# A change to a kernel

A Trainium2 kernel in raw Bass. Each change is traced through the code before it is run; then its result is given, and at the end why.

## The inputs

From the reference program:

~~~python
kernel_name = 'mk_early_fusion_d1_tok_img768_r4_d27c3e'
~~~

The reference program's inputs, by name, type and shape:

~~~text
x: float32 [32, 3, 224, 224]
txt: float32 [32, 128, 192]
L0_tok_W: float32 [192, 768]
L0_tok_b: float32 [192]
L0_attn_Wq: float32 [192, 192]
L0_attn_Wk: float32 [192, 192]
L0_attn_Wv: float32 [192, 192]
L0_ffn_norm1_w: float32 [192]
L0_ffn_norm1_b: float32 [192]
L0_ffn_qkv_w: float32 [576, 192]
L0_ffn_qkv_b: float32 [576]
L0_ffn_proj_w: float32 [192, 192]
L0_ffn_proj_b: float32 [192]
L0_ffn_norm2_w: float32 [192]
L0_ffn_norm2_b: float32 [192]
L0_ffn_w_gate: float32 [192, 8]
L0_ffn_W1: float32 [8, 192, 768]
L0_ffn_b1: float32 [8, 768]
L0_ffn_W2: float32 [8, 768, 192]
L0_ffn_b2: float32 [8, 192]
~~~

## The kernel

This version passes the check below. Parts that the changes do not touch are left out, as marked.

~~~python
from contextlib import ExitStack
import concourse.bass as bass
from concourse import mybir
ALU = mybir.AluOpType
ACT = mybir.ActivationFunctionType
F32 = mybir.dt.float32
F16 = mybir.dt.float16
BF16 = mybir.dt.bfloat16
U32 = mybir.dt.uint32
I32 = mybir.dt.int32
AX = mybir.AxisListType
B, CH, IMG, PATCH = 32, 3, 224, 16
D, HID, E, HEADS = 192, 768, 8, 12
HD = D // HEADS
GRID = IMG // PATCH
NPATCH = GRID * GRID
NTEXT = 128
T = NPATCH + NTEXT
TP = 108
NT = T // TP
PT1 = NPATCH - TP
KA, KB = 128, D - 128
RH = D // 2
NC = HID // 128
NG3 = HEADS // 4
IMROWS = CH * PATCH
BIG = 32768.0
WSC = 64.0
EPS = 1e-5
SCALE1 = float(D) ** -0.5
SCALE2 = float(HD) ** -0.5
GR = 16
NG = B // GR
TILE = 256
NTL = (T * 2 * GR + E * (TILE - 1)) // TILE
PER_TURN = NTL // GR
# ... lines 37 to 43 stand in the diff
C_ID, C_M64, C_MQ = 0, 128, 129
C_EPS, C_POW, C_REV = 130, 133, 139
C_COS = C_REV + NT * E
C_SIN = C_COS + 2 * T
C_MASK = C_SIN + 2 * T
C_U = C_MASK + TP
C_BASE = C_U + TP
C_BT = C_BASE + NG * E
C_J = C_BT + NG * E
C_I = C_J + NJ
C_LE = C_I + NTL
C_TOK = C_LE + E * E
C_N = C_TOK + NT
XIN = 6 * 16
FRONT_STEPS, BACK_STEPS = 6, 17
FRONT = dict(
    xin=XIN, text=32,
    emb=1, tr1=1, qk1=2, v1=1, s1=1, p1t=1, pv1=1, tr2=1, qk2=3, v2=1,
    tr1h=2, v1e=1, e1=2, p1e=1, tr2h=2, qkh=3, v2e=1,
    he=1, var0=1, n0=1, tr1l=1, rm=2, m1=2, rcp=1, h1=1, var1=1, n1=1, xf=1, tr2l=1, qkl=3, fstep=FRONT_STEPS,
    eps0=1, is0=1, rs=2, eps1=3, is1=1, hb=1)
BACK = dict(
    keep=16, s=18, mt=3, st=18, pv=3, pj=1, tr3=1, gate=1, pos=1,
    nm=3, ex=18, xm=1, xh=1, th=1,
    mx=18, sums=3, inv=3, no=3, x1=1, cx=1, ch=1, var3=1, n3=1, logit=1, hot=1, tin=1, gt2=1, pos2=1, bstep=BACK_STEPS,
    rr=1, eps3=1, is3=1, xl=1, scat=96)
EXPERT = dict(
    rows0=16, rows1=16, rows2=16, up0=16, up1=16, up2=16, down0=32, down1=32, down2=32, gm=PER_TURN, gs=PER_TURN, gb=PER_TURN, ad0=32, ad1=32, ad2=32,
    x_full=PER_TURN, w1=3 * PER_TURN, o_full=PER_TURN, x_evac=PER_TURN, gelu=3 * PER_TURN, y_done=PER_TURN)
PER = FRONT | BACK | EXPERT
FROM_ZERO = ("scat", "ad0", "ad1", "ad2")
AHEAD = dict(
    SP=("xin", "text", "keep", "rows0", "rows1", "rows2", "up0", "up1", "up2", "down0", "down1", "down2"),
    PE=("emb", "tr1", "qk1", "v1", "s1", "p1t", "pv1", "tr2", "qk2", "v2", "s", "mt", "st", "pv", "pj", "tr3", "gate",
        "pos", "x_full", "w1", "o_full"),
    ACT=("tr1h", "v1e", "e1", "p1e", "tr2h", "qkh", "v2e", "nm", "ex", "xm", "xh", "th", "x_evac", "gelu"),
    DVE=("he", "var0", "n0", "tr1l", "rm", "m1", "rcp", "h1", "var1", "n1", "xf", "tr2l", "qkl", "fstep", "mx", "sums",
         "inv", "no", "x1", "var3", "n3", "logit", "hot", "tin", "gt2", "pos2", "bstep", "y_done", "gs", "gm"),
# ... lines 82 to 197 left out
            for k in range(2 * E):
                out.insert(3 * k + 2, ("stage", k))
        return out
def freed_by(turn, step):
    out = []
    for bank in turn.plan.banks[step]:
        users = [s for s in turn.plan.schedule if bank in turn.plan.banks.get(s, ())]
        here = users.index(step)
        before = [(s, 0) for s in users[:here][::-1]] + [(s, 1) for s in users[here:][::-1]]
        for s, ago in before:
            item = turn.of(s)
            if item is None:
                continue
            name = FREED[s[0]]
            out.append((name, item - ago, PER[name] if name in SINGLE else nth(s) + 1))
            break
    return out
def left_by(turn):
    out = []
    for bank in range(8):
        users = [s for s in turn.plan.schedule if bank in turn.plan.banks.get(s, ()) and turn.of(s) is not None]
        if users:
            name = FREED[users[-1][0]]
            out.append((name, turn.of(users[-1]), PER[name] if name in SINGLE else nth(users[-1]) + 1))
    return out
def build_program(nc, x, txt, tok_w, tok_b, wq, wk, wv, n1w, n1b, qkv_w, qkv_b, proj_w, proj_b, n2w, n2b,
                  w_gate, w1, b1, w2, b2, const, xbuf, w1p, qbd, out):
    with ExitStack() as ctx:
        def sb(name, shape, dt):
            return ctx.enter_context(nc.sbuf_tensor(name, shape, dt))
        def sem(name):
            return ctx.enter_context(nc.semaphore(name))
        tokW = sb("tokW", [128, PATCH // 2, D], F32)
        attWa = sb("attWa", [128, 2, 3 * D], F16)
        attWb = sb("attWb", [128, 2, 3 * D], F16)
        qkvWa = sb("qkvWa", [128, 2, 6 * 128 + D], F16)
        qkvWb = sb("qkvWb", [128, 2, 6 * 128 + D], F16)
# ... lines 235 to 241 stand in the diff
        qmb = sb("qmb", [128, 3], F32)
        cst = sb("cst", [128, C_N], F32)
        ident = cst[:, C_ID:C_ID + 128]
        m64, mq = (cst[:, c:c + 1] for c in (C_M64, C_MQ))
        rev = cst[0:TP, C_REV:C_REV + NT * E].rearrange("p (t e) -> p t e", t=NT)
        id16 = sb("id16", [128, 128], F16)
        idb = sb("idb", [TP, TP], BF16)
        maskb = sb("maskb", [TP, TP], BF16)
        U16 = sb("U16", [TP, TP], F16)
        ones16 = sb("ones16", [TP, TP], F16)
        big16 = sb("big16", [128, TP], F16)
        ximg = sb("ximg", [128, GRID * IMG], F32)
        H = sb("H", [TP, NT, D], F32)
        Nrm = sb("Nrm", [TP, NT, D], F32)
        XT = sb("XT", [128, 3, T], F16)
        trm = sb("trm", [128, T], F16)
        tmp = sb("tmp", [RH, 2, 2, 2, T], F32)
        V1 = sb("V1", [TP, NT, D], F32)
        P1 = sb("P1", [TP, NT, T], F32)
        P1T = sb("P1T", [TP, 2, T], F32)
        st6f = sb("st6f", [TP, NT, 6], F32)
        mvf = sb("mvf", [TP, NT, 2], F32)
        vef = sb("vef", [TP, 2, NT], F32)
        rsf = sb("rsf", [TP, 2, NT], F32)
        nm1 = sb("nm1", [TP, 3, NT], F32)
        qm = sb("qm", [128, 3, T], F16)
        QA = sb("QA", [128, 3, T], F16)
        KH = sb("KH", [128, 3, T], F16)
        KL = sb("KL", [128, 3, T], F16)
        Vp = sb("Vp", [TP, NT, HEADS, 32], F32)
        HB = sb("HB", [TP, NT, D], F32)
        XB = sb("XB", [TP, NT, D], F32)
        XC = sb("XC", [TP, NT, D], F32)
        HC = sb("HC", [TP, NT, D], F32)
        X1 = sb("X1", [TP, NT, D], F32)
        NB = sb("NB", [TP, NT, D], F32)
        MX = sb("MX", [TP, NT, NG3, 128], F32)
# ... lines 279 to 303 left out
        WF1 = sb("WF1", [128, 3, W1ROW], F32)
        WB1 = WF1[:, :, 0:2 * HID].bitcast(F16)
        WB2 = sb("WB2", [128, 3, NC, D], F32)
        B2t = sb("B2t", [128, 3, D], F32)
        XtR = sb("XtR", [128, 3, 2, XROW], F32)
        Xt = XtR[:, :, :, 0:D].bitcast(F16)
        grow = sb("grow", [128, 3, 2], F32)
# ... lines 311 to 313 left out
        big = sb("big", [128, 3 * NC * TILE + 6 * D], F32)
        hid = big[:, 0:3 * NC * TILE].rearrange("p (r c t) -> p r c t", r=3, c=NC)
        Yt = big[:, 3 * NC * TILE:].rearrange("p (r s d) -> p r s d", r=3, s=2)
# ... lines 317 to 343 left out
        gate_ready, b1_add, b1_out = (sem(n) for n in ("gate_ready", "b1_add", "b1_out"))
        w1_out = [sem(f"w1_out{i}") for i in range(3)]
# ... lines 346 to 390 left out
        def w1_rows(e, part_):
            return WB1[:, e % 3, 2 * HID * part_:2 * HID * (part_ + 1)].rearrange("p (s n) -> p s n", s=2)
        for e in range(E):
            stages.append((w1[e], None, HID, w1_rows(e, 0), 0, "w1"))
            stages.append((w1[e], 64, HID, w1_rows(e, 1), 1, "w1"))
# ... lines 396 to 412 left out
            return w[:, sel, 384 * i:384 * i + 384].rearrange("p (h a d) -> p h a d", h=HEADS, a=2)
        for part_, dst, c in (("a", qkvWa, 0), ("b", qkvWb, 1)):
            for i in range(2):
                preps.append(("qkv" + part_, i, 128, D, twice(dst, 0, i), twice(dst, 1, i), nw[:, c:c + 1]))
            preps.append(("qkv" + part_, 2, 128, D, dst[:, 0, 768:], dst[:, 1, 768:], nw[:, c:c + 1]))
        for half in range(2):
            preps.append(("proj", half, 128, 288, projW[:, :, 96 * half:96 * half + 96], None, 1.0))
        def prep_view(i):
            kind, at, rows, cols, hi, lo, scale = preps[i]
            v = PS[i % 3][0:rows, 0, 0:cols]
            if kind == "tok":
                v = v.rearrange("p (w n) -> p w n", w=2)
            if kind == "proj":
                v = v.rearrange("p (g n) -> p g n", g=3)
            if kind[:3] == "qkv" and at < 2:
                v = v.rearrange("p (h a d) -> p h a d", h=HEADS, a=1).to_broadcast([128, HEADS, 2, HD])
            return v, hi, lo, scale
        N_C = [0]
        block = ctx.enter_context(nc.Block())
        @block.sync
        def _(sp):
            def const_in(dst, src):
                sp.dma_start(dst, src, allow_slow_non_contiguous=True).then_inc(c_in, 16)
                N_C[0] += 16
            def stage(i):
                src, rows, cols, dst, c0, pick = stages[i]
                if i >= 4:
                    if stages[i - 4][5] == "gate":
                        sp.wait_ge(stg_hi, i - 3)
                    else:
                        sp.wait_ge(stg_lo, low_upto(i - 3))
                if i >= ATT + 4:
                    sp.wait_ge(stg_mm, (i - 4 - ATT) // 2 + 1)
                s = slot[i % 4]
                if rows is None:
                    sp.dma_start(s[:, 0:cols], src[0:128, :]).then_inc(stg_in[i % 4], 32)
                else:
                    for r in range(2):
# ... lines 451 to 457 stand in the diff
                rows = x[number(b)].rearrange("c (h r) w -> c r h w", r=PATCH)
                for odd in range(2):
                    for c in range(CH):
                        p = IMROWS * odd + PATCH * c
                        sp.dma_start(ximg[p:p + PATCH, :].rearrange("r (h w) -> r h w", h=GRID)[:, :, 0:IMG - odd],
                                     rows[c, :, :, odd:IMG]).then_inc(S["xin"], 16)
            def text(b):
                sp.wait_ge(S["xf"], due("xf", b - 1, 1))
                apart(sp)
                sp.wait_ge(S["n1"], due("n1", b - 1, 1))
                apart(sp)
                sp.wait_ge(S["hb"], due("hb", b - 1, 1))
                apart(sp)
                sp.dma_start(H[PT1:TP, 1, :], txt[number(b), 0:TP - PT1, :]).then_inc(S["text"], 16)
                sp.dma_start(H[:, 2, :], txt[number(b), TP - PT1:NTEXT, :]).then_inc(S["text"], 16)
            def keep(b):
                sp.wait_ge(S["rr"], due("rr", b, 1))
                apart(sp)
                sp.dma_start(out[number(b)].rearrange("(t p) d -> p t d", p=TP), R[:, :, :]).then_inc(S["keep"], 16)
            def load_rows(m, i):
                sp.wait_ge(S["x_full"], due("x_full", m - 1, i + 1))
                apart(sp)
                sp.wait_ge(S["gm"], due("gm", m - 1, i + 1))
                apart(sp)
                row = sp.value_load(tab[0:1, 1, bass.ds(local(m, i), 1)], min_val=0, max_val=TRASH)
                sp.dma_start(XtR[:, i, :, :], xbuf[bass.ds(row, TILE), :].rearrange("(s p) n -> p s n", p=128)
                             ).then_inc(S[f"rows{i}"], 16)
            def load_up(m, i):
                sp.wait_ge(S["gelu"], due("gelu", m - 1, 3 * i + 3))
                apart(sp)
# ... lines 488 to 494 stand in the diff
                apart(sp)
                sp.wait_ge(S["gb"], due("gb", m - 1, i + 1))
                apart(sp)
                e = sp.value_load(tab[0:1, 0, bass.ds(local(m, i), 1)], min_val=0, max_val=E - 1)
                sp.dma_start(WB2[:, i, :, :], w2[bass.ds(e, 1), :, :].rearrange("a (c p) n -> p (a c) n", p=128)
                             ).then_inc(S[f"down{i}"], 16)
                sp.dma_start(B2t[:, i, :], b2[bass.ds(e, 1), :].to_broadcast([128, D])).then_inc(S[f"down{i}"], 16)
            def pads(g):
                sp.wait_ge(tab_set, g + 1)
                sp.wait_ge(S["scat"], due("scat", GR * (g + 1) - 1, 96))
                apart(sp)
                sp.wait_ge(S["keep"], due("keep", GR * (g + 1) - 1, 16))
                apart(sp)
                for e in range(E):
                    row = sp.value_load(tpad[0:1, e:e + 1], min_val=0, max_val=TRASH - TILE)
                    sp.dma_start(xbuf[bass.ds(row, TILE), :].rearrange("(s p) n -> p s n", p=128),
                                 zrow[:, :, :].to_broadcast([128, 2, XROW])).then_inc(pad_out, 16)
                sp.wait_ge(pad_out, 16 * (E * (g + 1) + 1))
            def run(turn, begin=None):
                plan[0] = turn.plan
                for step in turn.steps():
                    item = turn.of(step)
                    if step[0] == "stage":
                        if step[1] + 2 < 2 * E:
                            stage(EARLY + step[1] + 2)
                        if step[1] % 2 == 1 and step[1] >= 3:
                            expert_out(step[1] // 2 - 1)
                    elif step[0] == "xin":
                        if not (isinstance(item, int) and item == B - 1):
                            image(item + 1)
                        if begin is not None:
                            pads(begin)
                            for i in range(PER_TURN):
                                load_rows(GR * begin, i)
                                load_up(GR * begin, i)
                                load_down(GR * begin, i)
                    elif step[0] == "text":
                        text(item)
# ... lines 533 to 539 left out
                        load_down(item + 1, step[1])
            one_ahead(sp, "SP")
            sp.dma_start(cst[:, :], const).then_inc(k_in, 16)
            sp.wait_ge(pad_set, 1)
            sp.dma_start(tokS, tok_w.rearrange("(a p) n -> p a n", p=96)).then_inc(big_in, 16)
            sp.dma_start(qkvS, qkv_w.rearrange("(a p) n -> p a n", p=96)).then_inc(big_in, 16)
            for a in range(2):
                for g in range(NG3):
                    sp.dma_start(projS[:, a, g, :].rearrange("p (j r) -> p j r", r=32)[:, :, 0:HD],
                                 proj_w[96 * a:96 * a + 96, 64 * g:64 * g + 64].rearrange("p (j r) -> p j r", r=HD)
                                 ).then_inc(big_in, 16)
            image(0)
            sp.dma_start(nrow, n1b.rearrange("(a n) -> a n", a=1).to_broadcast([96, D])).then_inc(n_in, 16)
            sp.dma_start(sred[:, 0:6], qkv_b.rearrange("(a p) -> p a", p=96), allow_slow_non_contiguous=True).then_inc(n_in, 16)
            sp.dma_start(sred[:, 6:8], proj_b.rearrange("(a p) -> p a", p=96), allow_slow_non_contiguous=True).then_inc(n_in, 16)
            for c, v in ((0, n1w), (2, n2w), (4, n2b)):
                const_in(nw[:, c:c + 1], v[0:128].rearrange("(p a) -> p a", a=1))
                for r in range(2):
                    const_in(nw[64 * r:64 * r + 64, c + 1:c + 2], v[128:D].rearrange("(p a) -> p a", a=1))
            const_in(tokb[:, :], tok_b.rearrange("(a n) -> a n", a=1).to_broadcast([TP, D]))
            for i in range(4):
                stage(i)
            for e in range(E):
                const_in(b1s[:, e, 0:NC], b1[e].rearrange("(c p) -> p c", p=128))
            sp.wait_ge(qb_ready, 1)
            sp.dma_start(qbd.rearrange("(a p) -> p a", p=96), sred[:, 0:6], allow_slow_non_contiguous=True).then_inc(qb_out, 16)
            sp.wait_ge(qb_out, 16)
            sp.dma_start(vrow, qbd[2 * D:].rearrange("(a n) -> a n", a=1).to_broadcast([96, D])).then_inc(vr_in, 16)
            for j in range(4):
                for a in range(2):
                    sp.dma_start(qkb[32 * j + HD * a:32 * j + HD * a + HD, :],
                                 qbd[0:2 * D].rearrange("(i j d) -> j d i", j=4, d=HD)[j],
                                 allow_slow_non_contiguous=True).then_inc(qb_in, 16)
            for i in range(4, EARLY + 2):
                stage(i)
            sp.wait_ge(zero_set, 2)
            sp.dma_start(xbuf[TRASH:TRASH + TILE, :].rearrange("(s p) n -> p s n", p=128),
                         zrow[:, :, :].to_broadcast([128, 2, XROW])).then_inc(pad_out, 16)
# ... lines 578 to 590 stand in the diff
            run(Turn(BOTH, B - 1, B - 2, B - 3, B - 1 - LAG))
            run(Turn(BOTH, None, B - 1, B - 2, B - LAG))
            run(Turn(BOTH, None, None, B - 1, B + 1 - LAG))
            pads(1)
            for m in range(B + 2 - LAG, GR):
                run(Turn(TILES, None, None, None, m))
            with sp.Fori(GR, B - 1) as b:
                run(Turn(TILES, None, None, None, Batch(b)))
            run(Turn(TILES, None, None, None, B - 1, last=True))
            sp.wait_ge(S["keep"], due("keep", B - 1, 16))
        @block.gpsimd
        def _(pool):
            nc.gpsimd.memset(big[0:96, 2688:3456], 0.0).then_inc(pad_set, 1)
            nc.gpsimd.memset(Vp[:, :, :, :], 1.0).then_inc(pad_set, 1)
            nc.gpsimd.memset(MX[:, :, :, :], 0.0).then_inc(pad_set, 1)
            nc.gpsimd.memset(big16[:, :], BIG).then_inc(pad_set, 1)
            nc.gpsimd.memset(zrow[:, :, :], 0.0).then_inc(zero_set, 1)
            pool.wait_ge(zero_set, 1)
            nc.gpsimd.memset(zrow[:, :, D:D + 1], NOWHERE).then_inc(zero_set, 1)
            nc.gpsimd.memset(ones16[:, :], 1.0)
            nc.gpsimd.memset(hot16[:, NT, :], 0.0).then_inc(zero_set, 1)
            one_ahead(pool, "POOL")
            pool.wait_ge(big_in, 128)
            for i in range(PATCH // 4):
                if i >= 2:
                    pool.wait_ge(prep_full, i - 1)
                for w in range(2):
                    for a in range(2):
                        src = tokS[:, a, :].rearrange("p (r w c) -> p w c r", r=PATCH, w=PATCH)
                        for odd in range(2):
                            last = nc.gpsimd.tensor_copy(
                                tokD[:, i % 2, 2 * w + a, IMROWS * odd:IMROWS * (odd + 1)].rearrange(
                                    "p (c r) -> p c r", c=CH), src[:, 4 * i + 2 * w + odd])
                last.then_inc(tok_dup, 1)
            pool.wait_ge(k_in, 16)
            def eps(n):
                return cst[0:TP, C_EPS:C_EPS + n]
            def power(n):
                return cst[0:TP, C_POW:C_POW + n]
# ... lines 630 to 681 left out
            def scatter(b):
# ... lines 683 to 686 left out
                for k in range(2):
                    for t in range(NT):
                        nc.gpsimd.indirect_dma_start(
                            xbuf[:, :], bass.IndirectOffsetOnAxis(ap=DST[:, NT * k + t:NT * k + t + 1], axis=0),
                            XR[:, t, :], None).then_inc(S["scat"], 16)
            def gb(m, i):
# ... lines 693 to 697 left out
                for s_ in range(2):
                    last = nc.gpsimd.tensor_scalar(GB[:, i % 2, s_, :],
                                                   B2t[:, i, :], grow[:, i, s_:s_ + 1], None, ALU.mult)
                last.then_inc(S["gb"], 1)
            def add(m, i):
# ... lines 703 to 708 left out
                for s_ in range(2):
                    nc.gpsimd.indirect_dma_start(
                        rows_out, bass.IndirectOffsetOnAxis(ap=tokn[:, i, s_:s_ + 1], axis=0), Yt[:, i, s_, :], None,
# ... lines 712 to 734 left out
                        xl(b)
                    elif kind == "scat":
                        scatter(b)
                    elif kind == "gb":
                        gb(b, step[1])
                    elif kind == "ad":
                        add(b, step[1])
            run(Turn(BOTH, 0, None, None, None))
            run(Turn(BOTH, 1, 0, None, None))
            with pool.Fori(2, LAG) as b:
                run(Turn(ATTEND, Batch(b), Batch(b) - 1, Batch(b) - 2, None))
            with pool.Fori(LAG, B - 1) as b:
                run(Turn(BOTH, Batch(b), Batch(b) - 1, Batch(b) - 2, Batch(b) - LAG))
            run(Turn(BOTH, B - 1, B - 2, B - 3, B - 1 - LAG))
            run(Turn(BOTH, None, B - 1, B - 2, B - LAG))
            run(Turn(BOTH, None, None, B - 1, B + 1 - LAG))
            for m in range(B + 2 - LAG, GR):
                run(Turn(TILES, None, None, None, m))
            with pool.Fori(GR, B - 1) as b:
                run(Turn(TILES, None, None, None, Batch(b)))
            run(Turn(TILES, None, None, None, B - 1, last=True))
            for i in range(PER_TURN):
                pool.wait_ge(S[f"ad{i}"], due(f"ad{i}", B - 1, 32))
        @block.scalar
        def _(act):
            one_ahead(act, "ACT")
            act.wait_ge(k_in, 16)
            nc.scalar.activation(U16[:, :], cst[0:TP, C_U:C_U + TP], ACT.Copy)
            nc.scalar.activation(id16[:, :], ident, ACT.Copy)
            nc.scalar.activation(idb[:, :], ident[0:TP, 0:TP], ACT.Copy)
            nc.scalar.activation(maskb[:, :], cst[0:TP, C_MASK:C_MASK + TP], ACT.Copy).then_inc(act_const, 1)
            act.wait_ge(c_in, N_C[0])
            for i in range(len(preps)):
                v, hi, lo, scale = prep_view(i)
                act.wait_ge(prep_full, i + 1)
                nc.scalar.activation(hi, v, ACT.Identity, scale=scale).then_inc(prep_hi, 1)
            def stage(i):
                v, hi, lo, scale = stage_views(i)
# ... lines 773 to 779 stand in the diff
            for i in range(EARLY):
                stage(i)
            act.wait_ge(bias_ready, 1)
            act.wait_ge(pad_set, 4)
            def tr1h(b):
                act.wait_ge(S["tr1"], due("tr1", b, 1))
                act.wait_ge(S["qk2"], due("qk2", b - 1, 3))
                act.wait_ge(S["v2"], due("v2", b - 1, 1))
                ps = pair(("tr1",))
                nc.scalar.activation(XT[:, 0, :], ps[:, 0, 0:T], ACT.Copy).then_inc(S["tr1h"], 1)
                nc.scalar.activation(trm[:, :], ps[:, 1, 0:T], ACT.Identity, scale=m64).then_inc(S["tr1h"], 1)
            def tr2h(b):
                act.wait_ge(S["tr2"], due("tr2", b, 1))
                act.wait_ge(S["qk1"], due("qk1", b, 2))
                act.wait_ge(S["v1"], due("v1", b, 1))
                ps = pair(("tr2",))
                nc.scalar.activation(XT[:, 0, :], ps[:, 0, 0:T], ACT.Copy).then_inc(S["tr2h"], 1)
                nc.scalar.activation(trm[:, :], ps[:, 1, 0:T], ACT.Identity, scale=m64).then_inc(S["tr2h"], 1)
            def v1e(b):
                act.wait_ge(S["v1"], due("v1", b, 1))
                act.wait_ge(S["pv1"], due("pv1", b - 1, 1))
                ps = pair(("v1",))
                nc.scalar.activation(V1[:, 0:2, :].rearrange("p t d -> p (t d)"), ps[0:TP, 0, 0:2 * D], ACT.Copy)
                nc.scalar.activation(V1[:, 2, :], ps[0:TP, 1, 0:D], ACT.Copy).then_inc(S["v1e"], 1)
            def e1(b):
                act.wait_ge(S["p1t"], due("p1t", b - 1, 1))
                ps = pair(("s1",))
                for t in range(NT):
                    if t != 1:
                        act.wait_ge(S["m1"], due("m1", b, t // 2 + 1))
                    w = TP * (t + 1)
                    done = nc.scalar.activation(P1[:, t, 0:w], ps[0:TP, t // 2, TP * (t % 2):TP * (t % 2) + w], ACT.Exp,
                                                bias=nm1[:, 0, t:t + 1], accum_out=nm1[:, 1, t:t + 1])
                    if t:
                        done.then_inc(S["e1"], 1)
            def p1e(b):
                act.wait_ge(S["p1t"], due("p1t", b, 1))
                act.wait_ge(S["pv1"], due("pv1", b - 1, 1))
# ... lines 818 to 837 left out
            def ex(b, p):
# ... lines 839 to 843 left out
                at = 2 * (p % 9)
                nc.scalar.activation(Pr[:, at:at + 2, :], pair(("st", p))[0:TP, :, 0:T], ACT.Exp,
# ... lines 846 to 862 left out
            def ge(m, i, u):
# ... lines 864 to 867 left out
                for c in (2 * u, 2 * u + 1):
                    last = nc.scalar.activation(hid[:, i, c, :], ps[:, TILE * (c % 2):TILE * (c % 2) + TILE], ACT.Gelu,
                                                bias=WF1[:, i, 2 * HID + c:2 * HID + c + 1], scale=1.0 / WSC)
# ... lines 871 to 925 left out
        def _(dve):
# ... lines 927 to 1055 left out
            def rm(b, i):
# ... lines 1057 to 1059 left out
                for a, c in ((0, C_COS), (1, C_SIN)):
                    turn_by = cst[0:RH, c + T * i:c + T * i + T].rearrange("p (a t) -> p a t", a=1).to_broadcast([RH, 2, T])
# ... lines 1062 to 1098 left out
            def no(b, g):
# ... lines 1100 to 1103 left out
                at = rsi[:, g % 2, :]
                nc.vector.stream_shuffle(at, ps, [16 + i % 16 for i in range(32)]).then_inc(S["sums"], 1)
                dve.wait_ge(S["sums"], due("sums", b, g + 1))
                nc.vector.reciprocal(at, at).then_inc(S["inv"], 1)
                dve.wait_ge(S["inv"], due("inv", b, g + 1))
                dve.wait_ge(S["pj"], due("pj", b - 1, 1))
                nc.vector.tensor_tensor(Os[:, g, :], ps, at, ALU.mult).then_inc(S["no"], 1)
# ... lines 1111 to 1179 left out
            def row(c, n):
                return cst[0:TP, c:c + n]
            def tables(g, attended):
# ... lines 1183 to 1188 left out
                at = row(C_I, NTL)
# ... lines 1190 to 1198 left out
                        dve.wait_ge(S[f"down{i}"], due(f"down{i}", GR * g - 1, 32))
                    dve.wait_ge(pad_out, 16 * (E * g + 1))
                nc.vector.tensor_copy(tpad[:, :], carry[0:1, :])
                tab_done(nc.vector.tensor_tensor(count, carry[:, :], base, ALU.subtract))
                tab_done(nc.vector.tensor_tensor(tbj[:, :, :], deep(count, E, NJ),
                                                 row(C_J, NJ).rearrange("p (a j) -> p a j", a=1).to_broadcast([TP, E, NJ]),
                                                 ALU.is_gt))
                tab_done(nc.vector.tensor_reduce(tiles, tbj[:, :, :], AX.X, ALU.add))
                tab_done(nc.vector.tensor_tensor(tbl[:, :, :], wide_e(tiles, E),
                                                 row(C_LE, E * E).rearrange("p (e f) -> p e f", e=E), ALU.mult))
                tab_done(nc.vector.tensor_reduce(upto, tbl[:, :, :], AX.X, ALU.add))
                tab_done(nc.vector.tensor_tensor(skip, upto, tiles, ALU.subtract))
                tab_done(nc.vector.scalar_tensor_tensor(begin, skip, -float(TILE), base_t, ALU.mult, ALU.add))
                tab_done(nc.vector.tensor_tensor(tge[:, :, 1:E + 1], deep(at, NTL, E), wide_e(upto, NTL), ALU.is_ge))
                tab_done(nc.vector.tensor_tensor(toh[:, :, :], tge[:, :, 0:E], tge[:, :, 1:E + 1], ALU.subtract))
                tab_done(nc.vector.tensor_reduce(tbo[:, 0, :], tge[:, :, 1:E + 1], AX.X, ALU.add))
                tab_done(nc.vector.tensor_tensor(toh[:, :, :], wide_e(begin, NTL), toh[:, :, :], ALU.mult))
                tab_done(nc.vector.tensor_reduce(tbo[:, 1, :], toh[:, :, :], AX.X, ALU.add))
                tab_done(nc.vector.scalar_tensor_tensor(tbo[:, 2, :], at, float(TILE), tbo[:, 1, :], ALU.mult, ALU.add))
                nc.vector.tensor_scalar(tab[:, 0, :], tbo[0:1, 0, :], float(E - 1), None, ALU.min)
                nc.vector.tensor_scalar(tab[:, 1, :], tbo[0:1, 2, :], float(TRASH), float(TRASH), ALU.add,
                                        ALU.min).then_inc(tab_set, 1)
                dve.wait_ge(tab_set, g + 1)
                if g + 1 < NG:
                    restart(g + 1)
            def restart(g):
                nc.vector.tensor_copy(carry[:, :], cst[0:TP, C_BASE + E * g:C_BASE + E * g + E]).then_inc(carry_set, 1)
                dve.wait_ge(carry_set, g + 1)
            def yv(m, i):
                dve.wait_ge(S["o_full"], due("o_full", m, i + 1))
                dve.wait_ge(S["gb"], due("gb", m, i + 1))
                dve.wait_ge(S[f"ad{i}"], due(f"ad{i}", m - 1, 32))
                for s_ in range(2):
                    last = nc.vector.scalar_tensor_tensor(Yt[:, i, s_, :], bank(("W2", i, 0))[:, D * s_:D * s_ + D],
                                                          grow[:, i, s_:s_ + 1], GB[:, i % 2, s_, :], ALU.mult, ALU.add)
                last.then_inc(S["y_done"], 1)
            def gm(m, i):
                dve.wait_ge(S[f"rows{i}"], due(f"rows{i}", m, 16))
# ... lines 1237 to 1243 stand in the diff
            def run(turn):
                plan[0] = turn.plan
                fsteps[0] = bsteps[0] = 0
                for step in turn.steps():
                    kind = step[0]
                    if kind == "stage":
                        stage(EARLY + step[1])
                        continue
                    b = turn.of(step)
                    if kind == "he":
                        he(b)
                    elif kind == "st0":
                        st0(b)
                    elif kind == "st1":
                        st1(b)
                    elif kind == "st3":
                        st3(b)
                    elif kind == "n0":
                        n0(b)
                    elif kind == "n1":
                        n1(b)
                    elif kind == "xf":
                        xf(b)
                    elif kind == "n3":
                        n3(b)
                    elif kind == "tr1l":
                        turned(b, "tr1")
                    elif kind == "tr2l":
                        turned(b, "tr2")
                    elif kind == "rm":
                        rm(b, step[1])
                    elif kind == "m1":
                        m1(b)
                    elif kind == "rcp":
                        rcp(b)
                    elif kind == "h1":
                        h1(b)
                    elif kind == "qkl":
                        qkl(b, step[1])
                    elif kind == "mx":
                        mx(b, step[1])
                    elif kind == "no":
                        no(b, step[1])
                    elif kind == "x1":
                        x1(b)
                    elif kind == "gt1":
                        gt1(b)
                    elif kind == "gt2":
                        gt2(b)
                    elif kind == "pos2":
                        pos2(b)
                    elif kind == "gm":
                        gm(b, step[1])
                    elif kind == "yv":
                        yv(b, step[1])
                assert turn.front is None or fsteps[0] == FRONT_STEPS, fsteps
                assert turn.close is None or bsteps[0] == BACK_STEPS, bsteps
            dve.wait_ge(zero_set, 3)
            restart(0)
# ... lines 1303 to 1309 stand in the diff
            with dve.Fori(2, LAG - 1) as b:
                run(Turn(ATTEND, Batch(b), Batch(b) - 1, Batch(b) - 2, None))
            tables(0, LAG - 3)
            run(Turn(ATTEND, LAG - 1, LAG - 2, LAG - 3, None))
            with dve.Fori(LAG, B - 1) as b:
                run(Turn(BOTH, Batch(b), Batch(b) - 1, Batch(b) - 2, Batch(b) - LAG))
            run(Turn(BOTH, B - 1, B - 2, B - 3, B - 1 - LAG))
            run(Turn(BOTH, None, B - 1, B - 2, B - LAG))
            run(Turn(BOTH, None, None, B - 1, B + 1 - LAG))
            tables(1, B - 1)
            for m in range(B + 2 - LAG, GR):
                run(Turn(TILES, None, None, None, m))
            with dve.Fori(GR, B) as b:
                run(Turn(TILES, None, None, None, Batch(b)))
        @block.tensor
        def _(pe):
            one_ahead(pe, "PE")
            pe.wait_ge(k_in, 16)
            pe.wait_ge(big_in, 128)
            def turn_twice(ps, c0, src, n):
                nc.tensor.transpose(ps[:, c0:c0 + n], src[:, D - 128:D], ident[0:n, 0:n])
                return nc.tensor.transpose(ps[0:KB, c0:c0 + n], src[:, KA:D], ident[0:n, 0:n])
            for i, (kind, at, rows, cols, _hi, _lo, _sc) in enumerate(preps):
                ps = PS[i % 3][:, 0, :]
                if i >= 3:
                    if preps[i - 3][5] is None:
                        pe.wait_ge(prep_hi, i - 2)
                    else:
                        pe.wait_ge(prep_lo, sum(q[5] is not None for q in preps[0:i - 2]))
                if kind == "tok":
                    pe.wait_ge(tok_dup, i + 1)
                    for n in range(4):
                        last = nc.tensor.transpose(ps[0:96, 96 * n:96 * n + 96], tokD[:, i % 2, n, :], ident[0:96, 0:96])
                elif kind == "qkva":
                    for a in range(2):
                        last = nc.tensor.transpose(ps[:, 96 * a:96 * a + 96], qkvS[:, 2 * at + a, 0:KA], ident[0:96, 0:96])
                elif kind == "qkvb":
                    for a in range(2):
                        last = turn_twice(ps, 96 * a, qkvS[:, 2 * at + a, :], 96)
                else:
                    pe.wait_ge(proj_ready, 1)
                    for g in range(NG3):
                        last = nc.tensor.transpose(ps[:, 96 * g:96 * g + 96], projS[:, at, g, :], ident[0:96, 0:96])
# ... lines 1353 to 1367 left out
            def stage(k):
# ... lines 1369 to 1373 left out
                for c in range(NC):
                    out_ap = PS[3][:, 1, NC * e + c:NC * e + c + 1]
# ... lines 1376 to 1433 left out
            def s1(turn, b):
# ... lines 1435 to 1437 left out
                for t in range(NT):
                    w = TP * (t + 1)
                    at = ps[0:TP, t // 2, TP * (t % 2):TP * (t % 2) + w]
                    for j in range(2):
                        nc.tensor.matmul(at, tmp[:, 0, j, 0, TP * t:w], tmp[:, 1, j, 0, 0:w], start=j == 0, stop=False)
                    last = nc.tensor.matmul(at[:, TP * t:w], idb[:, :], maskb[:, :], start=False, stop=True)
# ... lines 1444 to 1508 left out
            def pv(turn, b, g):
# ... lines 1510 to 1513 left out
                for kt in range(NT):
                    for j in range(4):
                        at = 2 * ((6 * g + 2 * kt + j // 2) % 9) + j % 2
                        last = nc.tensor.matmul(ps[32 * j:32 * j + 32, 0:T], Vp[:, kt, 4 * g + j, :], Pr[:, at, :],
# ... lines 1518 to 1554 left out
            def w1_unit(turn, m, i, u):
# ... lines 1556 to 1560 left out
                for c in (2 * u, 2 * u + 1):
                    w = [WB1[:, i, HID * k + 128 * c:HID * k + 128 * c + 128] for k in range(4)]
# ... lines 1563 to 1566 left out
            def w2_half(turn, m, i, s_):
# ... lines 1568 to 1571 left out
                last = chain(bank(("W2", i, 0))[:, D * s_:D * s_ + D],
                             [(hid[:, i, c, 128 * s_:128 * s_ + 128], WB2[:, i, c, :]) for c in range(NC)])
# ... lines 1574 to 1649 left out
def shape_constants():
    import numpy as np
    c = np.zeros((128, C_N), np.float32)
    p = np.arange(128)
    c[:, C_ID:C_ID + 128] = np.eye(128, dtype=np.float32)
    c[:, C_M64] = p >= 64
    c[:, C_MQ] = p % 32 >= HD
    j = np.arange(RH, dtype=np.float32)
    theta = np.power(np.float32(10000.0), np.float32(-2.0) * j / np.float32(D), dtype=np.float32)
    ang = np.arange(T, dtype=np.float32)[None, :] * theta[:, None]
    for i, scale in enumerate((SCALE1, 1.0)):
        c[0:RH, C_COS + T * i:C_COS + T * i + T] = np.cos(ang) * np.float32(scale)
        c[0:RH, C_SIN + T * i:C_SIN + T * i + T] = np.sin(ang) * np.float32(scale)
    q, k = np.arange(TP)[:, None], np.arange(TP)[None, :]
    c[0:TP, C_MASK:C_MASK + TP] = np.where(k <= q, 0.0, -1.0e30)
    c[:, C_EPS:C_POW] = EPS
    c[:, C_POW:C_REV] = -0.5
    c[:, C_REV:C_COS] = np.tile(np.arange(E, 0, -1, dtype=np.float32), NT)[None, :]
    c[:, C_U:C_U + TP] = (p[:, None] < np.arange(TP)[None, :])
    at = np.arange(NG * E, dtype=np.float32) * CAP
    c[:, C_BASE:C_BT] = at
    c[:, C_BT:C_J] = at - TRASH
    c[:, C_J:C_J + NJ] = np.arange(NJ) * TILE
    c[:, C_I:C_I + NTL] = np.arange(NTL)
    e = np.arange(E)
    c[0:TP, C_TOK:C_N] = np.arange(TP)[:, None] + TP * np.arange(NT)[None, :]
    c[:, C_LE:C_TOK] = (e[None, :] <= e[:, None]).reshape(-1)
    return c
def kernel(**inputs):
    import numpy as np
    import concourse.bacc as bacc
    from concourse.bass_utils import run_bass_kernel_spmd as run
    nc = bacc.Bacc("TRN2", target_bir_lowering=False, num_devices=1)
    nc.disable_value_cache = True
    arrays, args = {}, []
    for name in _INS:
        a = np.ascontiguousarray(inputs[name])
        arrays[f"in_{name}"] = a
        args.append(nc.dram_tensor(f"in_{name}", a.shape, mybir.dt.from_np(a.dtype), kind="ExternalInput").ap())
    arrays["in_const"] = shape_constants()
# ... lines 1690 to 1696 stand in the diff
~~~

## The check

Each version is built for the chip and then run in the instruction-level simulator with its race detector on. The run must end, and the outputs must be finite and agree with the reference within bounds. A version can fail by a data race, a semaphore race, a deadlock, NaN or inf, wrong values, a read of memory that it has not written, or a refusal by the build. The simulator fills memory that was never written with NaN and refuses most reads of bytes that still belong to an earlier tile. The race detector takes semaphore waits and drains, with what follows from them, as order. Queue order serves between TensorE's matmuls and transposes, except in the row-tile case below; on another engine it does not order a compute instruction's write after an earlier compute instruction's read, whatever the distance. It also counts as data races, when nothing orders them, two engines on one PSUM bank and 32-partition quadrant, reads included; two matmuls from different row tiles of one tiling mode into one bank and quadrant; and two Pool instructions in which different Q7 cores both read or both write the same 16 partitions, the cores being counted from each operand's start partition. A wait on an engine's compute instruction covers its earlier compute instructions. Most reads of SBUF or PSUM bytes last written under another tensor's name are refused, padding included.

## Change 1, to the kernel above

~~~diff
--- before.py
+++ after.py
@@ -37,7 +37,9 @@
 CAP = T * GR + TILE
 NJ = -(-T * GR // TILE)
 TRASH = NG * E * CAP
-W1ROW = 2 * HID + NC + 1
+PIECES = 4
+PIECE = (2 * HID + NC + 1 + PIECES - 1) // PIECES
+W1ROW = PIECES * PIECE
 XROW = D + 4
 NOWHERE = 16384.0
 LAG = GR + 3
@@ -235,7 +237,7 @@
         projW = sb("projW", [128, NG3, D], F32)
         gateW = sb("gateW", [128, 2, E], F32)
         gateb = sb("gateb", [TP, E], F32)
-        b1s = sb("b1s", [128, E, NC + 1], F32)
+        b1s = sb("b1s", [128, E, NC + 2], F32)
         tokb = sb("tokb", [TP, D], F32)
         nw = sb("nw", [128, 8], F32)
         qkb = sb("qkb", [128, 6], F32)
@@ -451,7 +453,10 @@
                         sp.dma_start(s[64 * r:64 * r + 64, 0:cols], src[128:D, :]).then_inc(stg_in[i % 4], 16)
             def expert_out(e):
                 sp.wait_ge(stg_lo, low_upto(EARLY + 2 * e + 2))
-                sp.dma_start(w1p[e, :, 0:2 * HID], WF1[:, e % 3, 0:2 * HID]).then_inc(w1_out[e % 3], 16)
+                k = PIECES - 1
+                sp.dma_start(w1p[e, 0:k].rearrange("k p n -> p k n"),
+                             WF1[:, e % 3, 0:k * PIECE].rearrange("p (k n) -> p k n", k=k)).then_inc(w1_out[e % 3], 16)
+                sp.dma_start(w1p[e, k, :, 0:2 * HID - k * PIECE], WF1[:, e % 3, k * PIECE:2 * HID]).then_inc(w1_out[e % 3], 16)
             def image(b):
                 sp.wait_ge(S["emb"], due("emb", b - 1, 1))
                 apart(sp)
@@ -488,7 +493,8 @@
                 sp.wait_ge(S["gm"], due("gm", m - 1, i + 1))
                 apart(sp)
                 e = sp.value_load(tab[0:1, 0, bass.ds(local(m, i), 1)], min_val=0, max_val=E - 1)
-                sp.dma_start(WF1[:, i, :], w1p[bass.ds(e, 1), :, :].rearrange("a p n -> (a p) n")
+                sp.dma_start(WF1[:, i, :].rearrange("p (k n) -> p k n", k=PIECES),
+                             w1p[bass.ds(e, 1), :, :, :].rearrange("a k p n -> p (a k) n")
                              ).then_inc(S[f"up{i}"], 16)
             def load_down(m, i):
                 sp.wait_ge(S["o_full"], due("o_full", m - 1, i + 1))
@@ -578,13 +584,14 @@
             run(Turn(BOTH, 0, None, None, None))
             expert_out(E - 1)
             sp.wait_ge(b1_add, 1)
-            sp.dma_start(w1p[:, :, 2 * HID:].rearrange("e p n -> p e n"), b1s[:, :, :]).then_inc(b1_out, 16)
+            at = 2 * HID - (PIECES - 1) * PIECE
+            sp.dma_start(w1p[:, PIECES - 1, :, at:at + NC + 2].rearrange("e p n -> p e n"), b1s[:, :, :]).then_inc(b1_out, 16)
             run(Turn(BOTH, 1, 0, None, None))
             with sp.Fori(2, LAG - 1) as b:
                 run(Turn(ATTEND, Batch(b), Batch(b) - 1, Batch(b) - 2, None))
             sp.wait_ge(b1_out, 16)
             for r in range(3):
-                sp.wait_ge(w1_out[r], 16 * len(range(r, E, 3)))
+                sp.wait_ge(w1_out[r], 32 * len(range(r, E, 3)))
             run(Turn(ATTEND, LAG - 1, LAG - 2, LAG - 3, None), begin=0)
             with sp.Fori(LAG, B - 1) as b:
                 run(Turn(BOTH, Batch(b), Batch(b) - 1, Batch(b) - 2, Batch(b) - LAG))
@@ -773,7 +780,7 @@
                 act.wait_ge(stg_in[i % 4], 32 * (i // 4 + 1))
                 if i >= EARLY + 6:
                     e = (i - EARLY) // 2
-                    act.wait_ge(w1_out[e % 3], 16 * (e // 3))
+                    act.wait_ge(w1_out[e % 3], 32 * (e // 3))
                 if i == EARLY:
                     act.wait_ge(nb_ready, 1)
                 nc.scalar.activation(hi, v, ACT.Identity, scale=scale).then_inc(stg_hi, 1)
@@ -1237,7 +1244,7 @@
                 dve.wait_ge(S[f"up{i}"], due(f"up{i}", m, 16))
                 dve.wait_ge(S[f"ad{i}"], due(f"ad{i}", m - 1, 32))
                 nc.vector.tensor_copy(tokn[:, i, :], XtR[:, i, :, D])
-                nc.vector.scalar_tensor_tensor(grow[:, i, :], XtR[:, i, :, D + 1], WF1[:, i, W1ROW - 1:W1ROW],
+                nc.vector.scalar_tensor_tensor(grow[:, i, :], XtR[:, i, :, D + 1], WF1[:, i, 2 * HID + NC:2 * HID + NC + 1],
                                                XtR[:, i, :, D + 3], ALU.is_equal, ALU.mult).then_inc(S["gs"], 1)
                 dve.wait_ge(S["gs"], due("gs", m, i + 1))
                 nc.vector.tensor_tensor(grow[:, i, :], grow[:, i, :], XtR[:, i, :, D + 2], ALU.add).then_inc(S["gm"], 1)
@@ -1303,7 +1310,8 @@
             nc.vector.tensor_copy(token[:, :], cst[0:TP, C_TOK:C_TOK + NT])
             run(Turn(BOTH, 0, None, None, None))
             dve.wait_ge(stg_mm, 1 + E)
-            nc.vector.tensor_copy(b1s[:, :, NC], cst[:, C_REV:C_REV + E])
+            for k in range(2):
+                nc.vector.tensor_copy(b1s[:, :, NC + k], cst[:, C_REV:C_REV + E])
             nc.vector.tensor_tensor(b1s[:, :, 0:NC], b1s[:, :, 0:NC],
                                     PS[3][:, 1, 0:E * NC].rearrange("p (e c) -> p e c", e=E), ALU.add).then_inc(b1_add, 1)
             run(Turn(BOTH, 1, 0, None, None))
@@ -1690,7 +1698,7 @@
     args.append(nc.dram_tensor("in_const", (128, C_N), F32, kind="ExternalInput").ap())
     out = nc.dram_tensor("out", (B, T, D), F32, kind="ExternalOutput").ap()
     xbuf = nc.dram_tensor("xbuf", (TRASH + TILE, XROW), F32, kind="Internal").ap()
-    w1p = nc.dram_tensor("w1p", (E, 128, W1ROW), F32, kind="Internal").ap()
+    w1p = nc.dram_tensor("w1p", (E, PIECES, 128, PIECE), F32, kind="Internal").ap()
     qbd = nc.dram_tensor("qbd", (3 * D,), F32, kind="Internal").ap()
     build_program(nc, *args, xbuf, w1p, qbd, out)
     return run(nc, [arrays], core_ids=[0]).results[0]["out"]
~~~

### Trace

1. The diff in order.
   - Constants: adds `PIECES`, `PIECE`, and recomputes `W1ROW`.
   - `b1s` goes from [128, E, NC+1] to [128, E, NC+2].
   - `expert_out`: one DMA becomes two, both on `w1_out[e % 3]`.
   - `load_up`: `WF1[:, i, :]` is viewed as four pieces and the source as `p (a k) n`.
   - SP tail: the `b1s` store goes to piece 3 from column `at`; the `w1_out` waits become `32 * len(...)`.
   - ACT `stage`: the wait becomes `32 * (e // 3)`.
   - DVE `gm`: the scalar column becomes `2 * HID + NC`.
   - DVE setup: two copies of the `C_REV` columns.
   - DRAM `w1p` becomes (E, PIECES, 128, PIECE).

2. Constants. 2*HID = 1536 and NC = 6, so the old row was 1543. `PIECE` = (1543 + 3) // 4 = 386 and `W1ROW` = 4 * 386 = 1544. `WF1` becomes [128, 3, 1544] F32. `WB1 = WF1[:, :, 0:2 * HID].bitcast(F16)` still takes 1536 words, which is 3072 halves. `w1_rows` takes halves 0:1536 and 1536:3072, inside that view. The single pad column is 1543.

3. Space. `WF1` grows by 3 * 4 = 12 bytes per partition and `b1s` by 8 * 4 = 32 bytes, 44 in all. Many allocations are in left-out lines, so no total can be formed; the growth is small.

4. `expert_out` shapes. With k = 3, the first destination is `w1p[e, 0:3]`, shape [3, 128, 386], rearranged to [128, 3, 386]. The source `WF1[:, r, 0:1158]` viewed as `p (k n)` is [128, 3, 386], so the shapes match. The second destination is `w1p[e, 3, :, 0:378]`, since 1536 - 1158 = 378, and its source is `WF1[:, r, 1158:1536]`, 378 columns. Together they carry columns 0..1535 exactly once. In the source the partition step is in dim 0 only and the later dims stay inside the row, as the Trainium skill's DMA page requires.

5. Is every word of `w1p` written before `load_up` reads it? Pieces 0 to 2 are whole. Piece 3 has 0:378 from `expert_out`. The `b1s` store uses `at` = 1536 - 3 * 386 = 378 and covers 378:378 + 8 = 386, the end of the piece. Its shape is [E, 128, 8], rearranged to [128, 8, 8], equal to `b1s[:, :, :]`. There is no gap, and the end is in bounds.

6. Which experts are stored? In `run`, odd `step[1]` from 3 to 15 gives `expert_out(step[1] // 2 - 1)`, e = 0 to 6. Then `expert_out(E - 1)` gives 7. All eight are covered.

7. Is the widened `b1s` fully written? Columns 0:6 come from `const_in(b1s[:, e, 0:NC], ...)` and the add. Columns 6 and 7 come from the loop `for k in range(2)`. Both copies precede the `tensor_tensor` that increments `b1_add`, and a wait on that covers earlier DVE instructions. SP has `sp.wait_ge(b1_add, 1)` before its store. The two copies and the add write disjoint columns, and the copies read `cst` only. `cst[:, C_REV:C_REV + E]` is 8 of 24 columns, filled on all 128 partitions by `c[:, C_REV:C_COS]`. The pad column 1543 therefore holds real numbers.

8. `load_up`. Destination: 1544 = 4 * 386, viewed as [128, 4, 386]. Source: `w1p[bass.ds(e, 1), ...]` as `p (a k) n`, with a = 1; a and k are adjacent, so they merge to 4 entries with step 128 * 386. This has the form of the `w2` load, `p (a c) n`. Word n of piece k lands in column 386k + n, the inverse of step 4. Column 1536 + c is piece 3 word 378 + c, which is b1 c, as GELU's bias `2 * HID + c` expects. One DMA of 16 remains, matching `up0=16` in `EXPERT`.

9. `gm`. `WF1[:, i, 2 * HID + NC:2 * HID + NC + 1]` is column 1542, word 384 of piece 3, which is `b1s` column 6, the `C_REV` value. The old index `W1ROW - 1` was 1542 too. It remains a [128, 1] operand.

10. Semaphore counts. Each expert now adds 32 to `w1_out[e % 3]`. r = 0 has e = 0, 3, 6; r = 1 has 1, 4, 7; r = 2 has 2, 5. The totals are 96, 96 and 64, and SP waits for `32 * 3`, `32 * 3` and `32 * 2`. ACT at i = EARLY + 6 has e = 3 and waits for 32 on `w1_out[0]`; at EARLY + 10, e = 5, 32 on `w1_out[2]`; at EARLY + 15, e = 7, 64 on `w1_out[1]`.

11. Can a wait be met by the wrong mix of increments? The Trainium skill's DMA page warns that two DMAs in flight on one semaphore can fill each other's counts. Here the wait is for the sum of both, so neither pair of 16 can be missing. Could expert 3's stores already add to `w1_out[0]` while ACT waits for 32? `expert_out(3)` first waits `stg_lo` for the stages of expert 3, which come after ACT's wait. That closes it for ACT. The left-out DVE `stage` lines are not shown, and whether they wait on `w1_out` cannot be read here.

12. Race between stores and later accesses. The two stores of one expert write disjoint DRAM. The `b1s` store writes words 378:386 of piece 3 while `expert_out` writes 0:378 of it: interleaved rows but disjoint bytes, as with columns 0:1536 and 1536 onward before. The first `load_up` comes in the turn with `begin=0`, after `sp.wait_ge(b1_out, 16)` and the three full `w1_out` waits, so both the DRAM writes and the reads of `WF1` have finished.

13. Deadlock. SP issues both stores back to back after the same `stg_lo` wait, with no wait between them. ACT's doubled thresholds equal the doubled increments, so no new cycle arises.

14. Legality. Every added access pattern has at most three dims and a contiguous last dim (386, 378 or 8 words), and a 128-partition outer dim. Descriptors per engine number tens, far below 65,535.

15. Weighing. No fault follows from the printed lines. The riskiest new access is the `load_up` read of piece 3, whose tail comes from another store; `sp.wait_ge(b1_out, 16)` and `sp.wait_ge(w1_out[r], 32 * len(range(r, E, 3)))` close it. The forecast is a pass, with the remaining risk in unseen space and unseen stage lines.

Verdict before the run: it passes the check (chance of passing: 90 in 100).

### Result

The version passed the check. It also gave the right result on a Trainium2 chip.

## Why change 1 passed

A near version produced NaN or inf:

~~~text
NonfiniteError: w1p has 128 nan elements, 0.06476683937823835%
~~~

From that version to this one:

~~~diff
--- before.py
+++ after.py
@@ -238,5 +238,5 @@
         gateW = sb("gateW", [128, 2, E], F32)
         gateb = sb("gateb", [TP, E], F32)
-        b1s = sb("b1s", [128, E, NC + 1], F32)
+        b1s = sb("b1s", [128, E, NC + 2], F32)
         tokb = sb("tokb", [TP, D], F32)
         nw = sb("nw", [128, 8], F32)
@@ -586,5 +586,5 @@
             sp.wait_ge(b1_add, 1)
             at = 2 * HID - (PIECES - 1) * PIECE
-            sp.dma_start(w1p[:, PIECES - 1, :, at:at + NC + 1].rearrange("e p n -> p e n"), b1s[:, :, :]).then_inc(b1_out, 16)
+            sp.dma_start(w1p[:, PIECES - 1, :, at:at + NC + 2].rearrange("e p n -> p e n"), b1s[:, :, :]).then_inc(b1_out, 16)
             run(Turn(BOTH, 1, 0, None, None))
             with sp.Fori(2, LAG - 1) as b:
@@ -1311,5 +1311,6 @@
             run(Turn(BOTH, 0, None, None, None))
             dve.wait_ge(stg_mm, 1 + E)
-            nc.vector.tensor_copy(b1s[:, :, NC], cst[:, C_REV:C_REV + E])
+            for k in range(2):
+                nc.vector.tensor_copy(b1s[:, :, NC + k], cst[:, C_REV:C_REV + E])
             nc.vector.tensor_tensor(b1s[:, :, 0:NC], b1s[:, :, 0:NC],
                                     PS[3][:, 1, 0:E * NC].rearrange("p (e c) -> p e c", e=E), ALU.add).then_inc(b1_add, 1)
~~~

Rule, from the message and the code: every word that a load takes from `w1p` must have been written first, padding included. The row grew from 1543 words to 4 × 386 = 1544, so column 1543, word 385 of the last piece, is padding that no printed instruction computes with. `load_up` still takes it, because it reads all of `w1p[bass.ds(e, 1), :, :, :]`.

`expert_out` writes pieces 0 to 2 and words 0:378 of piece 3, since 1536 − 1158 = 378. The `b1s` store at `at:at + NC + 2` writes 378:386 and reaches the end. Its source holds real numbers in column 7 because `for k in range(2)` copies into `NC` and `NC + 1` before the add that raises `b1_add`; SP waits for that, and waits `b1_out` before the first load.

The near version had `b1s` with NC + 1 columns, stored `at:at + NC + 1`, words 378:385, and made one copy. Word 385 stayed as the simulator's NaN fill. One expert's slice has 4 × 128 × 386 = 197632 elements, and 128 of them are 0.0648 %, the printed share: one word per partition. No printed line uses column 1543 in arithmetic, so the read itself was reported.

The trace in hindsight. The forecast was right. Step 5 decided it by counting piece 3 as 0:378 plus 378:386, and step 7 by showing that both last columns of `b1s` are written before `b1_add`. One clause is false, without effect: step 14 gives every added access pattern a contiguous last dim, which holds for the DMAs, but the copies write `b1s[:, :, NC + k]` at a step of NC + 2 = 8 words, as the old copy did at a step of 7. Step 11 left the DVE `stage` lines open, and it takes the meaning of `low_upto` from its use, since the definition is left out; step 3 had no space total. The pass settles the build's space and, for the simulator, those waits; the chip run gave the right result. Step 15 named the piece 3 read as riskiest but cited only the waits; the coverage that the near version lacked is in steps 5 and 7.

To carry over. When a row in DRAM is padded to split it into equal pieces and a load takes whole pieces, add up the column ranges of all stores against the padded width, and check that the source of the pad is itself written.
